# A change to a kernel

A Trainium2 kernel in Tile for eight cores. Each change is traced through the code before it is run; then its result is given, and at the end why.

## The inputs

From the reference program:

~~~python
kernel_name = 'mk_adj_ffn_d1_adj_r2_f2d2fd'
~~~

The reference program's inputs, by name, type and shape, before any split over the cores:

~~~text
x: bfloat16 [10000, 128]
adj: bfloat16 [10000, 10000]
L0_gnn_item_feat: bfloat16 [10000, 128]
L0_gnn_W_item: bfloat16 [128, 128]
L0_gnn_b_item: bfloat16 [128]
L0_gnn_W_user: bfloat16 [128, 128]
L0_gnn_b_user: bfloat16 [128]
L0_ffn_W_ih: bfloat16 [512, 128]
L0_ffn_W_hh: bfloat16 [512, 128]
L0_ffn_b_ih: bfloat16 [512]
L0_ffn_b_hh: bfloat16 [512]
L0_ffn_W_lin: bfloat16 [2, 128]
L0_ffn_b_lin: bfloat16 [2]
L0_ffn_fw_att: bfloat16 [1, 128]
L0_ffn_bw_att: bfloat16 [1, 128]
~~~

## The kernel

This version passes the check below.

~~~python
import numpy as np
import ml_dtypes
import concourse.bass as bass
import concourse.tile as tile
from concourse import mybir
from concourse.expressions_rust import smin
from concourse.replica_groups import get_cc_xor_peer_info
ACT = mybir.ActivationFunctionType
ALU = mybir.AluOpType
BF = mybir.dt.bfloat16
F32 = mybir.dt.float32
U32 = mybir.dt.uint32
L = 20
K = 64
BATCH = [(4, 4)] * 3 + [(2, 2)] * 3 + [(1, 2)] * 2
STARTS = [min(63 * r, 436) for r in range(8)]
FIRST = [0] + [1] * 6 + [63 * 6 + 64 - 436]
TOL = 2.0 ** -6
HB = 8
W = 17
SOFT = 8
GSC = [0.5, 0.5, 1.0, 0.5]
def act(n):
    return 0.055 + 0.00083 * n
def dve(n):
    return 0.07 + 0.00104 * n
def pool(n):
    return 0.12 + 0.0021 * n
class Sched:
    def __init__(self):
        self.free, self.ev, self.res, self.chains = {}, {}, {}, []
        self.end = 0.0
    def add(self, gen, prio, t=0.0):
        c = dict(gen=gen, prio=prio, t=t, eng=None, req=None, dead=False)
        self.chains.append(c)
        self._next(c, None)
    def _next(self, c, val):
        try:
            c["req"] = c["gen"].send(val)
        except StopIteration:
            c["dead"] = True
    def signal(self, key, t=None):
        self.ev[key] = self.end if t is None else t
    def pool(self, name, bufs):
        self.res[name] = dict(bufs=bufs, n=0, rel={})
    def release(self, name, k):
        self.res[name]["rel"][k] = self.end
    def run(self):
        while True:
            self.chains = [c for c in self.chains if not c["dead"]]
            if not self.chains:
                return
            moved = False
            for c in sorted(self.chains, key=lambda c: (-c["prio"], c["t"])):
                while not c["dead"] and c["req"][0] != "op":
                    r = c["req"]
                    if r[0] == "wait":
                        if r[1] not in self.ev:
                            break
                        if self.ev[r[1]] > c["t"]:
                            c["t"], c["eng"] = self.ev[r[1]], None
                        self._next(c, None)
                    else:
                        p = self.res[r[1]]
                        k = p["n"]
                        if k >= p["bufs"] and k - p["bufs"] not in p["rel"]:
                            break
                        if k >= p["bufs"] and p["rel"][k - p["bufs"]] > c["t"]:
                            c["t"], c["eng"] = p["rel"][k - p["bufs"]], None
                        p["n"] += 1
                        self._next(c, (r[2](), k))
                    moved = True
            best = None
            for c in self.chains:
                if c["dead"] or c["req"][0] != "op":
                    continue
                _, eng, cost = c["req"]
                lat = (0.0 if eng == "PE" else 0.127) if c["eng"] == eng else 0.2 if c["eng"] == "PE" else 0.15
                c["s"] = max(c["t"] + lat, self.free.get(eng, 0.0))
                if best is None or c["s"] < best["s"]:
                    best = c
            if best is None:
                if moved:
                    continue
                raise RuntimeError([c["req"][:2] for c in self.chains])
            slack = min(0.3, best["req"][2])
            for c in self.chains:
                if not c["dead"] and c["req"][0] == "op" and c["req"][1] == best["req"][1] and c["prio"] > best["prio"] and c["s"] <= best["s"] + slack:
                    best = c
            _, eng, cost = best["req"]
            self.end = best["s"] + cost
            self.free[eng] = best["t"] = self.end
            best["eng"] = eng
            self._next(best, None)
def op(eng, cost):
    return ("op", eng, cost)
def wait(key):
    return ("wait", key)
def acq(name, make):
    return ("acq", name, make)
def input_shard_spec():
    return {}
def _tables():
    ident = np.eye(128, dtype=np.float32)
    cen = ident - 1.0 / 128
    avg = np.full((128, 128), 1.0 / 128, np.float32)
    core = np.zeros((8, 128), np.float32)
    for r in range(8):
        core[r, 0:8] = (np.arange(8) < r)
        core[r, 8:8 + K] = np.where(np.arange(K) >= FIRST[r], 0.0, -1e30)
    return np.concatenate([ident, cen, avg], 1).astype(ml_dtypes.bfloat16), core
def kernel(tc, ins, outs):
    nc = tc.nc
    out = outs[0]
    V, S, G, PE, SY = nc.vector, nc.scalar, nc.gpsimd, nc.tensor, nc.sync
    sqtab, coretab = _tables()
    t_sq = nc.inline_tensor(sqtab, name="sqtab")
    t_core = nc.inline_tensor(coretab, name="coretab")
    pid = SY.partition_id()
    row0 = SY.snap(smin(pid * 63, 436) * L, min_val=0, max_val=436 * L)
    pidx = SY.snap(pid, min_val=0, max_val=7)
    adjw = ins["adj"][bass.ds(row0, K * L), :]
    from contextlib import ExitStack
    with ExitStack() as es:
        cst = es.enter_context(tc.sbuf_pool(name="cst", bufs=1))
        big = es.enter_context(tc.sbuf_pool(name="big", bufs=1))
        wrk = es.enter_context(tc.sbuf_pool(name="wrk", bufs=2))
        ps_m = es.enter_context(tc.psum_pool(name="ps_m", bufs=2))
        ps_a = es.enter_context(tc.psum_pool(name="ps_a", bufs=2))
        ps_z = es.enter_context(tc.psum_pool(name="ps_z", bufs=2))
        E = mybir.EngineType
        fixed = es.enter_context(ExitStack())
        fixed.enter_context(tc.manual_schedule(engines={E.PE, E.DVE, E.Activation, E.Pool, E.SP}))
        NEWT = V
        pida = G.partition_id()
        pidx2 = G.snap(pida, min_val=0, max_val=7)
        N = L * K
        I32 = mybir.dt.int32
        feat = ins["L0_gnn_item_feat"]
        sq = cst.tile([128, 384], BF, name="sq")
        S.dma_start(out=sq[:], in_=t_sq[:, :])
        wnat = cst.tile([128, 10, 128], BF, name="wnat")
        S.dma_start(out=wnat[:, 0, :], in_=ins["L0_gnn_W_item"][:, :])
        xr = cst.tile([128, 10, 128], BF, name="xr")
        SY.dma_start(out=xr[:], in_=ins["x"][bass.ds(row0, K * L), :].rearrange("(p j) d -> p j d", j=10))
        bi = cst.tile([128, 128], BF, name="bi")
        S.dma_start(out=bi[:], in_=ins["L0_gnn_b_item"][:].partition_broadcast(128))
        Fr = big.tile([128, 40, 256], BF, name="Fr")
        for h in range(4):
            for q in range(4):
                a, b = 10 * h, min(10 * h + 10, 39)
                SY.dma_start(out=Fr[32 * q:32 * q + 32, a:b, :],
                             in_=feat[2500 * q + 64 * a:2500 * q + 64 * b, :].rearrange("(c j s) d -> j c (s d)", j=32, s=2))
        G.memset(Fr[:, 39, :], 0.0)
        for q in range(4):
            G.dma_start(out=Fr[32 * q:32 * q + 2, 39, :],
                        in_=feat[2500 * q + 2496:2500 * q + 2500, :].rearrange("(j s) d -> j (s d)", s=2))
        bu8 = cst.tile([128, 1], BF, name="bu8")
        G.dma_start(out=bu8[:], in_=ins["L0_gnn_b_user"][:].unsqueeze(1))
        zero = cst.tile([128, 512], BF, name="zero")
        V.memset(zero[:], 0.0)
        bcol = cst.tile([128, 8], BF, name="bcol")
        G.dma_start(out=bcol[:, 0:4], in_=ins["L0_ffn_b_ih"][:].rearrange("(j p) -> p j", j=4))
        G.dma_start(out=bcol[:, 4:8], in_=ins["L0_ffn_b_hh"][:].rearrange("(j p) -> p j", j=4))
        late = cst.tile([128, 8], BF, name="late")
        G.dma_start(out=late[:, 0:2], in_=ins["L0_ffn_W_lin"][:, :].rearrange("l h -> h l"))
        G.dma_start(out=late[:, 2:3], in_=ins["L0_ffn_fw_att"][:, :].rearrange("o h -> h o"))
        G.dma_start(out=late[:, 3:4], in_=ins["L0_ffn_bw_att"][:, :].rearrange("o h -> h o"))
        G.dma_start(out=late[:, 4:6], in_=ins["L0_ffn_b_lin"][:].partition_broadcast(128))
        pieces = []
        t0 = 0
        for b, (tb, nf) in enumerate(BATCH):
            nb = 40 // nf
            for f in range(nf):
                pieces.append(dict(b=b, t0=t0, tb=tb, f=f, last=f == nf - 1, blk0=f * nb, nb=nb,
                                   f0=64 * nb * f, f1=min(64 * nb * (f + 1), 2500), w=64 * nb))
            t0 += tb
        def load(p):
            w, tb = p["w"], p["tb"]
            raw = p["raw"]
            rv = raw[:, 0:tb * 2 * w].rearrange("p (t g f) -> p t g f", t=tb, g=2)
            n = p["f1"] - p["f0"]
            if n < w:
                G.memset(rv[:, :, :, n:w], 0.0)
            for q in range(4):
                src = adjw[:, 2500 * q + p["f0"]:2500 * q + p["f1"]].rearrange("(g k t) f -> k t g f", g=2, t=L)
                if tb == 1:
                    SY.dma_start(out=rv[32 * q:32 * q + 32, 0, :, 0:n], in_=src[:, p["t0"]])
                else:
                    for g in range(2):
                        SY.dma_start(out=rv[32 * q:32 * q + 32, :, g, 0:n], in_=src[:, p["t0"]:p["t0"] + tb, g])
        SY.dma_start(out=wnat[:, 1, :], in_=ins["L0_gnn_W_user"][:, :])
        SY.dma_start(out=wnat[:, 2:6, :], in_=ins["L0_ffn_W_ih"][:, :].rearrange("(j p) d -> p j d", p=128))
        SY.dma_start(out=wnat[:, 6:10, :], in_=ins["L0_ffn_W_hh"][:, :].rearrange("(j p) d -> p j d", p=128))
        core = cst.tile([128, 8], F32, name="core")
        G.dma_start(out=core[:], in_=t_core[bass.ds(pidx2, 1), 0:8].squeeze(0).partition_broadcast(128))
        maskf = cst.tile([128, K], F32, name="maskf")
        G.dma_start(out=maskf[:], in_=t_core[bass.ds(pidx2, 1), 8:8 + K].squeeze(0).partition_broadcast(128))
        idb, cen, avg = sq[:, 0:128], sq[:, 128:256], sq[:, 256:384]
        bi4 = cst.tile([128, 512], BF, name="bi4")
        for j in range(4):
            S.copy(bi4[:, 128 * j:128 * j + 128], bi[:])
        idft = cst.tile([128, 128], F32, name="idf")
        G.tensor_copy(idft[:], idb)
        idf = idft[:]
        onf = cst.tile([128, 128], F32, name="onf")
        V.memset(onf[:], 1.0)
        hE = cst.tile([128, K + 1], BF, name="hE")
        V.memset(hE[:], 0.0)
        CE = cst.tile([128, K + 1], F32, name="CE")
        V.memset(CE[:], 0.0)
        wl = cst.tile([128, 2, 128], BF, name="wl")
        V.memset(wl[:], 1.0)
        G1 = [cst.tile([128, 4 * K], F32, name=f"gp{i}") for i in range(2)]
        V.memset(G1[0][:, 3 * K:4 * K], 0.0)
        wT = cst.tile([128, 10, 128], BF, name="wT")
        sd = Sched()
        for nm, b in (("m", 2), ("acc", 2), ("zA", 2), ("zB", 2), ("ft", 3), ("raw", 4), ("rawl", 2), ("tr", 3), ("w", 1)):
            sd.pool(nm, b)
        psm = lambda n, dt=F32: acq("m", lambda: ps_m.tile([128, n], dt, name="m"))
        zt = lambda nm, n: acq(nm, lambda: ps_z.tile([128, n], F32, name=nm))
        for h in range(4):
            sd.signal(("F", h), 13.2 + 2.0 * h)
        hS = big.tile([128, 80, 128], BF, name="hS")
        xT = cst.tile([128, N], BF, name="xT")
        xhu = cst.tile([128, N], BF, name="xhu")
        fts = {}
        def weight(j):
            p, k = yield psm(128, BF)
            yield op("PE", 0.07)
            PE.transpose(p[:], wsub[:, j - 2, :] if 2 <= j < 6 else wnat[:, j, :], idb)
            yield op("Activation", 0.17)
            S.activation(wT[:, j, :], p[:], ACT.Copy, scale=1.0 if j < 2 else GSC[j - 2] if j < 6 else 0.5 * GSC[j - 6])
            sd.release("m", k)
            sd.signal(("w", j))
        def featT(par):
            for c4 in range(par, 20, 2):
                yield wait(("F", c4 // 5))
                ft, kf = yield acq("ft", lambda: wrk.tile([128, 512], BF, name="ft", bufs=3))
                nm = "acc" if par else "m"
                p, k = yield acq(nm, lambda: (ps_a if par else ps_m).tile([128, 512], BF, name=nm))
                yield op("PE", 0.27)
                for j in range(4):
                    bl = c4 * 4 + j
                    PE.transpose(p[:, 128 * j:128 * j + 128], Fr[:, bl // 2, 128 * (bl % 2):128 * (bl % 2) + 128], idb)
                if c4 >= HB and c4 % 4 == 3:
                    yield op("DVE", 0.331)
                    V.tensor_copy(ft[:], p[:])
                else:
                    yield op("Activation", 0.478)
                    S.copy(ft[:], p[:])
                sd.release(nm, k)
                fts[c4] = ft, kf
                sd.signal(("ft", c4))
        def featM(par):
            nm = "zB" if par else "zA"
            yield wait(("w", 0))
            for c4 in range(par, 20, 2):
                yield wait(("ft", c4))
                ft, kf = fts[c4]
                hp, k = yield zt(nm, 512)
                late_ = c4 >= HB
                yield op("PE", 0.54 if late_ else 0.27)
                if late_:
                    PE.matmul(hp[:], avg, bi4[:], start=True, stop=False)
                for j in range(4):
                    PE.matmul(hp[:, 128 * j:128 * j + 128], ft[:, 128 * j:128 * j + 128], wT[:, 0, :], start=not late_, stop=(j == 3 or not late_))
                sd.release("ft", kf)
                o = hS[:, 4 * c4:4 * c4 + 4, :].rearrange("p a d -> p (a d)")
                if late_:
                    yield op("Activation", 0.478)
                    S.copy(o, hp[:])
                else:
                    yield op("DVE", 0.6)
                    V.tensor_tensor(o, hp[:], bi4[:], ALU.add)
                sd.release(nm, k)
                sd.signal(("h", c4))
        vt = cst.tile([128, 4, 10], F32, name="vt")
        mean = cst.tile([128, 10], F32, name="mean")
        xc_ = cst.tile([128, 10, 128], BF, name="xc_")
        x2_ = cst.tile([128, 10, 128], BF, name="x2_")
        wide = lambda a: a.unsqueeze(2).broadcast_to([128, 10, 128])
        def newton(v, y, a, c, cost):
            yield op("DVE", cost)
            V.tensor_scalar(y.bitcast(I32), v.bitcast(I32), -0.5, float(0x5f3759df), ALU.mult, ALU.add)
            for _ in range(2):
                yield op("DVE", cost)
                V.tensor_tensor(a, y, y, ALU.mult)
                yield op("DVE", cost)
                V.scalar_tensor_tensor(c, v, -0.5, a, ALU.mult, ALU.mult)
                yield op("DVE", cost)
                V.scalar_tensor_tensor(y, c, 1.5, y, ALU.add, ALU.mult)
        def stats():
            yield op("DVE", 1.4)
            V.reduce_sum(mean[:], xr[:], axis=mybir.AxisListType.X)
            yield op("DVE", 0.08)
            V.tensor_scalar(mean[:], mean[:], 1.0 / 128, None, ALU.mult)
            yield op("Pool", 2.8)
            G.tensor_tensor(xc_[:], xr[:], wide(mean[:]), ALU.subtract)
            yield op("Pool", 2.8)
            G.tensor_tensor(x2_[:], xc_[:], xc_[:], ALU.mult)
            yield op("DVE", 1.4)
            V.reduce_sum(vt[:, 0, :], x2_[:], axis=mybir.AxisListType.X)
            yield op("DVE", 0.08)
            V.tensor_scalar(vt[:, 0, :], vt[:, 0, :], 1.0 / 128, 1e-5, ALU.mult, ALU.add)
            yield from newton(*(vt[:, i, :] for i in range(4)), 0.08)
            yield op("Pool", 2.8)
            G.tensor_tensor(xc_[:], xc_[:], wide(vt[:, 1, :]), ALU.mult)
            sd.signal("xc")
        def users(src, dst, key):
            for j0 in range(0, 10, 4):
                n = min(4, 10 - j0)
                p, k = yield psm(512, BF)
                yield op("PE", 0.07 * n)
                for j in range(n):
                    PE.transpose(p[:, 128 * j:128 * j + 128], src[:, j0 + j, :], idb)
                for u in range(2):
                    yield op("Activation", act(64 * n))
                    c = K * (10 * u + j0)
                    S.copy(dst[:, c:c + K * n].rearrange("p (j k) -> p j k", k=K),
                           p[:, 0:128 * n].rearrange("p (j k u) -> p u j k", u=2, k=K)[:, u])
                sd.release("m", k)
            sd.signal(key)
        def user_rows():
            yield from users(xr, xT, "xT")
            yield wait("xc")
            yield from users(xc_, xhu, "xhu")
        latef = cst.tile([128, 8], F32, name="latef")
        cc_ = cst.tile([128, 8], F32, name="cc_")
        wsub = cst.tile([128, 4, 128], BF, name="wsub")
        bu = cst.tile([128, 1], F32, name="bu")
        mask = cst.tile([128, K], BF, name="mask")
        dfw = cst.tile([128, 128], BF, name="dfw")
        dinc = cst.tile([128, 128], BF, name="dinc")
        coef = cst.tile([128, 8], F32, name="coef")
        def consts():
            yield op("Pool", 1.3)
            G.tensor_tensor(wsub[:], wnat[:, 2:6, :], wnat[:, 2:6, 127:128].broadcast_to([128, 4, 128]), ALU.subtract)
            yield op("Pool", 0.13)
            G.tensor_tensor(wsub[:, :, 127:128], bcol[:, 0:4].unsqueeze(2), bcol[:, 4:8].unsqueeze(2), ALU.add)
            for j in range(1, 10):
                yield from weight(j)
            sd.signal("w")
            yield op("Pool", 0.1)
            G.tensor_copy(bu[:], bu8[:])
            sd.signal("ind")
            yield op("Pool", 0.2)
            G.tensor_copy(mask[:], maskf[:])
            yield op("Pool", 0.1)
            G.tensor_copy(latef[:, 0:6], late[:, 0:6])
            for o, a, sc in ((0, (4, 5), 2.0), (1, (2, 3), 0.5)):
                yield op("DVE", 0.1)
                V.tensor_scalar(cc_[:, o:o + 1], latef[:, a[0]:a[0] + 1], latef[:, a[1]:a[1] + 1], sc, ALU.subtract, ALU.mult)
            yield op("DVE", 0.1)
            V.tensor_scalar(cc_[:, 2:3], latef[:, 3:4], 0.5, None, ALU.mult)
            yield op("DVE", 0.1)
            V.tensor_scalar(cc_[:, 3:4], latef[:, 2:3], -0.5, None, ALU.mult)
            for i in range(2):
                yield op("DVE", 0.2)
                V.tensor_scalar(wl[:, i, :], wl[:, i, :], latef[:, i:i + 1], [-1.0, 1.0][i], ALU.mult, ALU.mult)
            yield op("DVE", 0.2)
            V.tensor_scalar(dfw[:], idf, cc_[:, 3:4], None, ALU.mult)
            yield op("DVE", 0.2)
            V.tensor_scalar(dinc[:], idf, cc_[:, 1:2], None, ALU.mult)
            yield op("DVE", 0.2)
            V.tensor_scalar(coef[:], core[:], cc_[:, 1:2], cc_[:, 2:3], ALU.mult, ALU.add)
            sd.signal("consts")
        X1p = cst.tile([128, 10, K, 2], BF, name="X1p")
        Hb = cst.tile([128, 10, K, 2], BF, name="Hb")
        W2 = cst.tile([128, 10, K, 2], BF, name="W2")
        In = cst.tile([128, 10, K, 2], BF, name="In")
        tots = cst.tile([128, L], F32, name="tots")
        pre = cst.tile([128, 2], F32, name="pre")
        V.memset(pre[:], 0.0)
        V.memset(tots[:], 0.0)
        late_sum = [cst.tile([128, K], F32, name=f"late_sum{i}") for i in range(L - W)]
        lead = cst.tile([128, K, 2], BF, name="lead")
        G.memset(lead[:], 0.0)
        inr = [cst.tile([128, K], F32, name=f"inr{i}") for i in range(2)]
        def at(tl, t, a=0, b=K):
            return tl[:, t % 10, a:b, t // 10]
        xh = cst.tile([128, N], BF, name="xh")
        G.memset(xh[:], 1.0)
        GA = [cst.tile([128, 128], F32, name=f"ga{i}") for i in range(2)]
        GB = [cst.tile([128, 128], F32, name=f"gb{i}") for i in range(2)]
        hp1 = [cst.tile([128, K], BF, name=f"hp1_{i}") for i in range(2)]
        accs = {}
        def loads():
            T = 22.1
            for i, p in enumerate(pieces):
                nm = "rawl" if p["last"] else "raw"
                p["raw"], p["rk"] = yield acq(nm, lambda: big.tile([128, 5120], BF, name=nm, bufs=2 if p["last"] else 4))
                yield op("SP", 0.0)
                load(p)
                T = max(T, sd.end) + p["tb"] * 64 * 4 * (p["f1"] - p["f0"]) * 2 / 332e3
                sd.signal(("raw", i), T + 1.8)
        def turns():
            unit = 640
            for i, p in enumerate(pieces):
                yield wait(("raw", i))
                p["tr"], p["tk"] = yield acq("tr", lambda: wrk.tile([128, 5120], BF, name="tr", bufs=3))
                for u in range(p["tb"] * p["w"] // unit):
                    yield op("DVE", 0.735)
                    V.transpose(p["tr"][:, 2 * unit * u:2 * unit * (u + 1)].bitcast(U32),
                                p["raw"][:, 2 * unit * u:2 * unit * (u + 1)].bitcast(U32))
                sd.release("rawl" if p["last"] else "raw", p["rk"])
                sd.signal(("tr", i))
        def mms():
            for i, p in enumerate(pieces):
                n = K * p["tb"]
                yield wait(("tr", i))
                if p["f"] == 0:
                    acc, ka = yield acq("acc", lambda: ps_a.tile([128, 256], F32, name="acc"))
                    accs[p["b"]] = acc, ka
                acc, ka = accs[p["b"]]
                tr = p["tr"][:, 0:p["tb"] * 2 * p["w"]].rearrange("p (g f) -> p g f", f=p["w"])
                for c in range(p["nb"]):
                    bl = p["blk0"] + c
                    if i < 4:
                        yield wait(("h", bl // 2))
                    for s in range(2):
                        yield op("PE", 0.131 * n / 256 + 0.004)
                        mv = tr[:, :, 64 * c:64 * c + 64].rearrange("p g (i s) -> p g i s", s=2)[:, :, :, s]
                        PE.matmul(acc[:, 0:n], hS[:, 2 * bl + s, :], mv, start=(p["f"] == 0 and c == 0 and s == 0), stop=False)
                sd.release("tr", p["tk"])
                if p["last"]:
                    yield wait("xhu")
                    yield wait(("w", 1))
                    yield op("PE", 0.131 * n / 256)
                    PE.matmul(acc[:, 0:n], wT[:, 1, :], xhu[:, K * p["t0"]:K * p["t0"] + n], start=False, stop=True)
                    sd.signal(("acc", p["b"]))
        def newton_pool(hv, y, a, m):
            cols = [slice(i, i + 1) for i in range(m)]
            yield op("Pool", 0.15)
            G.tensor_scalar(y.bitcast(I32), hv.bitcast(I32), -0.5, float(0x5f3759df - 2 ** 30 - 2 ** 22), ALU.mult, ALU.add)
            for _ in range(2):
                yield op("Pool", 0.15 * m)
                for c in cols:
                    G.tensor_scalar(a[:, c], y[:, c], y[:, c], hv[:, c], ALU.mult, ALU.mult)
                yield op("Pool", 0.15 * m)
                for c in cols:
                    G.tensor_scalar(y[:, c], a[:, c], 1.5, y[:, c], ALU.add, ALU.mult)
        eps = cst.tile([128, 1], F32, name="eps")
        V.memset(eps[:], -0.5e-5)
        def finish(b):
            tb = BATCH[b][0]
            t0 = sum(x[0] for x in BATCH[:b])
            n = K * tb
            cols = slice(K * t0, K * t0 + n)
            sz = f"{n}"
            yield wait("ind")
            yield wait(("acc", b))
            acc, ka = accs[b]
            rl = wrk.tile([128, n], BF, name="rl" + sz)
            yield op("Activation", act(n))
            S.activation(rl[:], acc[:, 0:n], ACT.Relu, bias=bu[:])
            sd.release("acc", ka)
            sd.add(keep(rl, t0, tb), 1, sd.end)
            xc, k = yield psm(n)
            yield op("PE", 0.131 * n / 128)
            PE.matmul(xc[:], cen, xT[:, cols], start=True, stop=False)
            PE.matmul(xc[:], cen, rl[:], start=False, stop=True)
            s2 = wrk.tile([128, n], BF, name="s2" + sz)
            yield op("Activation", act(n))
            S.activation(s2[:], xc[:], ACT.Square)
            xs = wrk.tile([128, n], F32, name="xs" + sz)
            def centered(k):
                yield op("Activation", act(n))
                S.copy(xs[:], xc[:])
                sd.release("m", k)
                sd.signal(("xs", b))
            sd.add(centered(k), 6, sd.end)
            if n <= 64:
                va, k = yield psm(n)
                yield op("PE", 0.05)
                PE.matmul(va[:], avg, s2[:], start=True, stop=True)
                nt = wrk.tile([128, 4, n], F32, name="ntw")
                v, y, a, c = (nt[:, i, :] for i in range(4))
                yield op("DVE", dve(n))
                V.tensor_scalar(v, va[:], 1e-5, None, ALU.add)
                sd.release("m", k)
                yield from newton(v, y, a, c, dve(n))
                yield wait(("xs", b))
                yield op("DVE", dve(n))
                V.tensor_tensor(xh[0:127, cols], xs[0:127, :], y[0:127, :], ALU.mult)
            else:
                m = n // 128
                va, k = yield psm(m)
                yield op("PE", 0.07 * m)
                for i in range(m):
                    PE.matmul(va[:, i:i + 1], s2[:, 128 * i:128 * i + 128], avg[:, 0:1], start=True, stop=True)
                nt = wrk.tile([128, 3, m], F32, name="nt" + sz)
                hv, y, a = (nt[:, i, :] for i in range(3))
                yield op("Activation", 0.15)
                S.activation(hv, va[:], ACT.Identity, bias=eps[:], scale=-0.5)
                sd.release("m", k)
                yield from newton_pool(hv, y, a, m)
                yb = wrk.tile([128, 2, m], BF, name="yb" + sz)
                yield op("Pool", 0.15)
                G.tensor_copy(yb[:, 0, :], y)
                yield op("Pool", 0.18)
                G.tensor_tensor(yb[:, 1, :], y, yb[:, 0, :], ALU.subtract)
                rs, k = yield psm(n)
                yield op("PE", 0.131 * m)
                for i in range(m):
                    for h in range(2):
                        PE.matmul(rs[:, 128 * i:128 * i + 128], yb[:, h, i:i + 1].broadcast_to([128, 128]), idb, start=(h == 0), stop=(h == 1))
                yield wait(("xs", b))
                yield op("DVE", dve(n))
                V.tensor_tensor(xh[0:127, cols], xs[0:127, :], rs[0:127, :], ALU.mult)
                sd.release("m", k)
            for t in range(t0, t0 + tb):
                sd.signal(("xh", t))
        def keep(rl, t0, tb):
            for t in range(t0, t0 + tb):
                yield op("Pool", 0.27)
                G.tensor_tensor(at(X1p, t), rl[:, K * (t - t0):K * (t - t0) + K], xT[:, K * t:K * t + K], ALU.add)
        zs = {}
        def zpre(ps, nm, o, n):
            yield wait("ind")
            yield wait("w")
            for t in {1: range(W), 2: range(W), 3: range(W, L)}[ps]:
                yield wait(("xh", t))
                if ps == 2:
                    yield wait("p1")
                z, k = yield zt(nm, 4 * n)
                zs[ps, nm, t] = z, k
                for j in range(4):
                    yield op("PE", 0.03 * n / 32)
                    PE.matmul(z[:, j * n:(j + 1) * n], wT[:, 2 + j, :], xh[:, K * t + o:K * t + o + n], start=(j == 0), stop=False, skip_group_check=True)
                sd.signal(("z", ps, nm, t))
        def step(ps, nm, t, n, hprev, g, gn_c, hout):
            yield wait(("z", ps, nm, t))
            z, k = zs[ps, nm, t]
            if hprev is not None:
                yield op("PE", 0.12 * n / 32)
                for j in range(4):
                    PE.matmul(z[:, j * n:(j + 1) * n], wT[:, 6 + j, :], hprev, start=False, stop=(j == 3), skip_group_check=True)
            yield op("Activation", act(3 * n))
            S.activation(g[:, 0:3 * n], z[:, 0:3 * n], ACT.Tanh)
            tend = sd.end
            to = wrk.tile([128, n], F32, name="to" + nm)
            yield op("Activation", act(n))
            S.activation(to[:], z[:, 3 * n:4 * n], ACT.Tanh)
            sd.release(nm, k)
            P = wrk.tile([128, 2 * n], F32, name="P" + nm)
            yield op("DVE", dve(2 * n))
            V.scalar_tensor_tensor(P[:], g[:, 0:2 * n], 1.0, g[:, 2 * n:4 * n], ALU.add, ALU.mult)
            yield op("DVE", dve(n))
            V.scalar_tensor_tensor(gn_c, P[:, n:2 * n], 0.5, P[:, 0:n], ALU.mult, ALU.add)
            sd.signal(("c", ps, nm, t))
            tcn = wrk.tile([128, n], F32, name="tc" + nm)
            yield op("Activation", act(n) + 0.03)
            S.activation(tcn[:], gn_c, ACT.Tanh, scale=0.5)
            yield op("DVE", dve(n))
            V.scalar_tensor_tensor(hout, to[:], 1.0, tcn[:], ALU.add, ALU.mult)
        onb = cst.tile([128, 128], BF, name="onb")
        V.memset(onb[:], 1.0)
        one = cst.tile([128, 1], F32, name="one")
        V.memset(one[:], 1.0)
        half = cst.tile([128, 1], F32, name="half")
        V.memset(half[:], 0.5)
        def soft_step(t, hprev, g, gn_c, hout):
            yield wait(("z", 1, "zA", t))
            z, k = zs[1, "zA", t]
            if hprev is not None:
                yield op("PE", 0.2)
                for j in range(4):
                    PE.matmul(z[:, j * K:(j + 1) * K], wT[:, 6 + j, :], hprev, start=False, stop=(j == 3), skip_group_check=True)
            yield op("Activation", act(192))
            S.activation(g[:, 0:3 * K], z[:, 0:3 * K], ACT.Tanh)
            to = wrk.tile([128, K], F32, name="tozA")
            yield op("Activation", 0.11)
            S.activation(g[:, 0:K], g[:, 0:K], ACT.Identity, bias=one[:])
            yield op("Activation", 0.11)
            S.activation(g[:, K:2 * K], g[:, K:2 * K], ACT.Identity, bias=half[:], scale=half[:])
            yield op("Activation", 0.11)
            S.activation(to[:], z[:, 3 * K:4 * K], ACT.Tanh)
            sd.release("zA", k)
            P = wrk.tile([128, 2 * K], F32, name="PzA")
            yield op("Pool", 0.33)
            G.tensor_tensor(P[:], g[:, 0:2 * K], g[:, 2 * K:4 * K], ALU.mult)
            yield op("Pool", 0.26)
            G.tensor_tensor(gn_c, P[:, 0:K], P[:, K:2 * K], ALU.add)
            tcn = wrk.tile([128, K], F32, name="tczA")
            yield op("Activation", 0.14)
            S.activation(tcn[:], gn_c, ACT.Tanh, scale=0.5)
            yield op("Activation", 0.11)
            S.activation(to[:], to[:], ACT.Identity, bias=one[:])
            yield op("Pool", 0.26)
            G.tensor_tensor(hout, to[:], tcn[:], ALU.mult)
        def pass1():
            for t in range(W):
                hprev = None if t == 0 else hp1[(t + 1) % 2][:]
                cn = G1[(t + 1) % 2][:, 3 * K:4 * K]
                if t < SOFT:
                    yield from soft_step(t, hprev, G1[t % 2], cn, hp1[t % 2][:])
                else:
                    yield from step(1, "zA", t, K, hprev, G1[t % 2], cn, hp1[t % 2][:])
            sd.add(save(cn), 8, sd.end)
            for o, GX in ((0, GA), (32, GB)):
                yield op("DVE", 0.1)
                V.tensor_copy(GX[W % 2][:, 96:128], cn[:, o:o + 32])
            sd.signal("half")
        def pass1_half(nm, GX, o):
            yield wait("half")
            for t in range(W, L):
                hprev = hp1[(W - 1) % 2][:, o:o + 32] if t == W else at(Hb, t - 1, o, o + 32)
                cn = GX[(t + 1) % 2][:, 96:128] if t < L - 1 else CE[:, 1 + o:33 + o]
                ho = at(Hb, t, o, o + 32) if t < L - 1 else hE[:, 1 + o:33 + o]
                yield from step(3, nm, t, 32, hprev, GX[t % 2], cn, ho)
                sd.signal(("h1", nm, t))
        def join():
            yield wait(("h1", "zA", L - 1))
            yield wait(("h1", "zB", L - 1))
            sd.signal("p1")
            yield op("DVE", 0.1)
            V.tensor_copy(GA[0][:, 96:128], CE[:, 0:32])
            yield op("DVE", 0.1)
            V.tensor_copy(GB[0][:, 96:128], CE[:, 32:64])
            sd.signal("p2")
        CF = cst.tile([128, K], F32, name="CF")
        CW = cst.tile([128, K], F32, name="CW")
        def save(c):
            yield op("Pool", 0.26)
            G.tensor_copy(CW[:], c)
        def pass2(nm, GX, o):
            yield wait("p2")
            for t in range(W):
                hprev = hE[:, o:o + 32] if t == 0 else at(Hb, t - 1, o, o + 32)
                gn = GX[(t + 1) % 2][:, 96:128] if t < W - 1 else CF[:, o:o + 32]
                yield from step(2, nm, t, 32, hprev, GX[t % 2], gn, at(Hb, t, o, o + 32))
                sd.signal(("H", nm, t))
        halves = []
        def gate(t, total):
            if not halves:
                halves.append((yield acq("acc", lambda: ps_a.tile([128, 2 * K], F32, name="acc")))[0])
            d = halves[0][:, K * (t % 2):K * (t % 2) + K]
            yield op("PE", 0.15)
            PE.matmul(d, avg, mask[:], start=True, stop=False)
            PE.matmul(d, wl[:, 1, :], at(Hb, t), start=False, stop=False)
            PE.matmul(d, wl[:, 0, :], at(Hb, t), start=False, stop=True)
            sd.signal(("gate", t))
            if t < W - 1:
                yield wait(("c", 2, "zA", t + 1))
                yield wait(("c", 2, "zB", t + 1))
            yield op("DVE", 0.2)
            V.scalar_tensor_tensor(at(W2, t), d, cc_[:, 0:1], at(Hb, t), ALU.is_gt, ALU.mult, accum_out=total)
        def gates():
            yield wait("consts")
            for t in range(W, L):
                yield wait(("h1", "zA", t))
                yield wait(("h1", "zB", t))
                if t == L - 1:
                    yield op("Pool", 0.2)
                    G.tensor_copy(at(Hb, t), hE[:, 1:K + 1])
                yield from gate(t, tots[:, t:t + 1])
                s = late_sum[t - W]
                yield op("Pool", 0.26)
                if t == W:
                    G.tensor_copy(s[:], at(W2, t))
                else:
                    G.tensor_tensor(s[:], late_sum[t - W - 1][:], at(W2, t), ALU.add)
                yield op("Pool", 0.2)
                G.tensor_copy(at(In, t), s[:])
                sd.signal(("In", t))
            for t in range(W):
                yield wait(("H", "zA", t))
                yield wait(("H", "zB", t))
                yield from gate(t, tots[:, t:t + 1] if t < W - 1 else pre[:, 1:2])
                if t == 0:
                    yield op("Pool", 0.2)
                    G.tensor_copy(inr[0][:], at(W2, 0))
                elif t < W - 1:
                    yield op("Pool", 0.26)
                    G.tensor_tensor(inr[t % 2][:], inr[(t + 1) % 2][:], at(W2, t), ALU.add)
                else:
                    yield op("DVE", 0.14)
                    V.tensor_tensor(inr[t % 2][:], inr[(t + 1) % 2][:], at(W2, t), ALU.add)
                sd.signal(("inr", t))
                if t < W - 1:
                    yield op("Pool", 0.2)
                    G.tensor_copy(at(In, t), inr[t % 2][:])
                else:
                    yield op("Activation", 0.11)
                    S.copy(at(In, t), inr[t % 2][:])
                    yield op("Activation", 0.11)
                    S.copy(lead[:, :, 1], inr[t % 2][:])
                    sd.signal("lead")
                sd.signal(("In", t))
                if t == W - 2:
                    yield op("DVE", 0.09)
                    V.reduce_sum(pre[:, 0:1], tots[:], axis=mybir.AxisListType.X)
        GROUPS = [(0, 4), (4, 4), (8, 2)]
        pos = [None] * 3
        sc = cst.tile([128, K], F32, name="sc")
        V.memset(sc[:, 0:1], 0.0)
        pr = lambda tl: tl.rearrange("p k u -> p (k u)")
        def rows():
            yield wait("consts")
            last = W - 11
            for j in list(range(last + 1, 10)) + list(range(last + 1)):
                g = next(i for i, (j0, n) in enumerate(GROUPS) if j0 <= j < j0 + n)
                j0, n = GROUPS[g]
                if last - 1 <= j <= last:
                    yield wait(("gate", W - 1))
                if j <= last:
                    yield wait(("In", 10 + j))
                else:
                    yield wait(("In", j))
                    yield wait(("In", 10 + j))
                first = pos[g] is None
                if first:
                    if j0 < 8:
                        po, _ = yield psm(512)
                    else:
                        po, _ = yield acq("acc", lambda: ps_a.tile([128, 256], F32, name="acc"))
                    pos[g] = po
                o = pos[g][:, 128 * (j - j0):128 * (j - j0) + 128]
                for src, w in ((X1p, idb), (Hb, idb), (W2, dfw[:]), (In, dinc[:])):
                    yield op("PE", 0.07)
                    PE.matmul(o, pr(src[:, j]), w, start=first and src is X1p, stop=False, skip_group_check=True)
            yield wait("lead")
            for j in range(last + 1, 10):
                g = next(i for i, (j0, n) in enumerate(GROUPS) if j0 <= j < j0 + n)
                o = pos[g][:, 128 * (j - GROUPS[g][0]):128 * (j - GROUPS[g][0]) + 128]
                yield op("PE", 0.07)
                PE.matmul(o, pr(lead[:]), dinc[:], start=False, stop=False, skip_group_check=True)
        def totals():
            yield wait(("inr", W - 1))
            last = inr[(W - 1) % 2]
            yield op("DVE", 0.18)
            V.tensor_tensor_scan(sc[:, 1:K], last[:, 0:K - 1], late_sum[-1][:, 0:K - 1], 0.0, ALU.add, ALU.add)
        def serial(far):
            xa = lambda r, h: far[h][:, r, :].rearrange("p (t k) -> p t k", k=K)
            x1a = lambda r, h: far[2 + h][:, r, :].rearrange("p (j k u) -> p j k u", k=K, u=2)
            bases = [wrk.tile([128, 2, 10, K, 2], F32, name=f"base{i}", tag="tr", bufs=3) for i in range(3)]
            bases.append(big.tile([128, 2, 10, K, 2], F32, name="base3", tag="rawl", bufs=2))
            h = wrk.tile([128, 1], BF, name="sh", bufs=1)
            V.memset(h[:], 0.0)
            g = wrk.tile([128, 4], F32, name="sg", bufs=1)
            V.memset(g[:], 0.0)
            run = wrk.tile([128, 1], F32, name="srun", bufs=1)
            V.memset(run[:], 0.0)
            for r in range(8):
                base = bases[r // 2][:, r % 2]
                with tc.For_i(FIRST[r], K, 1) as k:
                    xc = wrk.tile([128, L], BF, name="sxc", bufs=1)
                    x1c = wrk.tile([128, L], BF, name="sx1c", bufs=1)
                    for i in range(2):
                        V.tensor_copy(xc[:, 10 * i:10 * i + 10], xa(r, i)[:, :, bass.ds(k, 1)].rearrange("p t o -> p (t o)"))
                        V.tensor_copy(x1c[:].rearrange("p (u j) -> p j u", u=2)[:, 5 * i:5 * i + 5, :].unsqueeze(2),
                                      x1a(r, i)[:, :, bass.ds(k, 1), :])
                    z = ps_z.tile([128, 4 * L], F32, name="zA")
                    for j in range(4):
                        PE.matmul(z[:, L * j:L * j + L], wT[:, 2 + j, :], xc[:], start=(j == 0), stop=False, skip_group_check=True)
                    zt_ = z[:].rearrange("p (j t) -> p t j", j=4)
                    hc = wrk.tile([128, L], BF, name="shc", bufs=1)
                    for t in range(L):
                        hp = h[:] if t == 0 else hc[:, t - 1:t]
                        for j in range(4):
                            PE.matmul(z[:, L * j + t:L * j + t + 1], wT[:, 6 + j, :], hp, start=False, stop=(j == 3), skip_group_check=True)
                        S.activation(g[:, 0:3], zt_[:, t, 0:3], ACT.Tanh)
                        so = wrk.tile([128, 1], F32, name="so", bufs=1)
                        S.activation(so[:], zt_[:, t, 3:4], ACT.Tanh)
                        sp = wrk.tile([128, 2], F32, name="sp", bufs=1)
                        V.scalar_tensor_tensor(sp[:], g[:, 0:2], 1.0, g[:, 2:4], ALU.add, ALU.mult)
                        V.scalar_tensor_tensor(g[:, 3:4], sp[:, 1:2], 0.5, sp[:, 0:1], ALU.mult, ALU.add)
                        stc = wrk.tile([128, 1], F32, name="stc", bufs=1)
                        S.activation(stc[:], g[:, 3:4], ACT.Tanh, scale=0.5)
                        V.scalar_tensor_tensor(hc[:, t:t + 1], so[:], 1.0, stc[:], ALU.add, ALU.mult)
                    V.tensor_copy(h[:], hc[:, L - 1:L])
                    d = ps_a.tile([128, L], F32, name="acc")
                    PE.matmul(d[:], wl[:, 1, :], hc[:], start=True, stop=False)
                    PE.matmul(d[:], wl[:, 0, :], hc[:], start=False, stop=True)
                    w2 = wrk.tile([128, L], F32, name="sw2", bufs=1)
                    V.scalar_tensor_tensor(w2[:], d[:], cc_[:, 0:1], hc[:], ALU.is_gt, ALU.mult)
                    inc = wrk.tile([128, L], F32, name="sinc", bufs=1)
                    V.tensor_tensor_scan(inc[:], w2[:], w2[:], run[:], ALU.add, ALU.bypass)
                    V.tensor_copy(run[:], inc[:, L - 1:L])
                    b = wrk.tile([128, L], F32, name="sb", bufs=1)
                    V.scalar_tensor_tensor(b[:], w2[:], cc_[:, 3:4], hc[:], ALU.mult, ALU.add)
                    V.scalar_tensor_tensor(b[:], inc[:], cc_[:, 1:2], b[:], ALU.mult, ALU.add)
                    V.tensor_tensor(b[:], b[:], x1c[:], ALU.add)
                    V.tensor_copy(base[:, :, bass.ds(k, 1), :], b[:].rearrange("p (u j) -> p j u", u=2).unsqueeze(2))
            V.tensor_tensor(run[:], run[:], cc_[:, 2:3], ALU.mult)
            for r in range(8):
                base = bases[r // 2][:, r % 2]
                F = FIRST[r]
                V.tensor_scalar(base[:, :, F:K, :], base[:, :, F:K, :], run[:], None, ALU.add)
                for j in range(10):
                    p = ps_m.tile([128, 128], F32, name="m")
                    PE.matmul(p[0:128 - 2 * F, :], base[:, j, F:K, :].rearrange("p k u -> p (k u)"), idf, start=True, stop=True)
                    ob = wrk.tile([128, 128], BF, name="sob")
                    S.copy(ob[0:128 - 2 * F, :], p[0:128 - 2 * F, :])
                    dst = out[(STARTS[r] + F) * L:(STARTS[r] + K) * L, :].rearrange("(p j) d -> p j d", j=10)
                    G.dma_start(out=dst[:, j, :], in_=ob[0:128 - 2 * F, :])
        every = cst.tile([128, 8, 2], F32, name="every")
        oks = cst.tile([128, 8, 2], F32, name="oks")
        ok = cst.tile([128, 2], F32, name="ok")
        V.memset(ok[:], 0.0)
        dd = cst.tile([128, 128], F32, name="dd")
        ces = ExitStack()
        net = {}
        def meet():
            yield wait("p2")
            yield op("Pool", 0.1)
            net["allo"] = big.tile([128, 8, 1280], BF, name="allo", tag="Fr")
            far = [big.tile([128, 8, 640], BF, name=f"far{i}", tag="raw", bufs=4) for i in range(4)]
            net["far"] = far
            cc = ces.enter_context(tc.collective(replica_groups=[list(range(8))], sems=10,
                                                 shared_outs=[every[:], oks[:], net["allo"][:]] + [f[:] for f in far]))
            net["cc"] = cc
            x1f = X1p[:].rearrange("p j k u -> p (j k u)")
            for f, src in zip(far, (xh[:, 0:640], xh[:, 640:1280], x1f[:, 0:640], x1f[:, 640:1280])):
                yield op("Pool", 0.1)
                cc.remote_dma_broadcast_einops(f[:], src, remote_sem=cc.sems[8], repeat="R p f -> S p R f")
            yield op("Pool", 0.1)
            cc.wait_inc(cc.sems[8], 64, acquire=[f[:] for f in far])
        def w0():
            p, k = yield zt("zA", 512)
            yield op("PE", 2.6)
            for _ in range(6):
                PE.matmul(p[:], zero[:, 0:128], zero[:], start=True, stop=True)
            sd.release("zA", k)
            yield from weight(0)
        sd.add(w0(), 5, 10.0)
        sd.add(stats(), 3, 13.0)
        sd.add(loads(), 9, 9.0)
        for par in range(2):
            sd.add(featT(par), 4, 13.0)
            sd.add(featM(par), 4, 13.0)
        sd.add(user_rows(), 2, 14.0)
        sd.add(consts(), 2, 21.0)
        sd.add(turns(), 1)
        sd.add(mms(), 1)
        for b in range(len(BATCH)):
            sd.add(finish(b), 7)
        sd.add(zpre(1, "zA", 0, K), 6)
        sd.add(pass1(), 8)
        for nm, GX, o in (("zA", GA, 0), ("zB", GB, 32)):
            sd.add(zpre(3, nm, o, 32), 6)
            sd.add(pass1_half(nm, GX, o), 8)
        sd.add(join(), 8)
        sd.add(zpre(2, "zA", 0, 32), 5)
        sd.add(zpre(2, "zB", 32, 32), 5)
        sd.add(pass2("zA", GA, 0), 8)
        sd.add(pass2("zB", GB, 32), 8)
        sd.add(gates(), 4)
        sd.add(rows(), 2)
        sd.add(totals(), 7)
        sd.add(meet(), 1)
        sd.run()
        cc, allo = net["cc"], net["allo"]
        cc.remote_dma_broadcast_einops(every[:], pre[:], remote_sem=cc.sems[7], repeat="R p f -> S p R f")
        cc.wait_inc(cc.sems[7], 16, acquire=[every[:]])
        V.tensor_tensor(dd[:, K:2 * K], CF[:], CW[:], ALU.subtract)
        V.tensor_tensor(dd[:, 0:K], at(Hb, W - 1), hp1[(W - 1) % 2][:], ALU.subtract)
        V.scalar_tensor_tensor(dd[:], dd[:], 1.0, dd[:], ALU.mult, ALU.mult)
        mk = cst.tile([128, 8, 2], F32, name="mk")
        st = cst.tile([128, 1], F32, name="st")
        V.scalar_tensor_tensor(mk[:], every[:], 1.0, coef[:].unsqueeze(2).broadcast_to([128, 8, 2]), ALU.mult, ALU.mult, accum_out=st[:])
        hi = cst.tile([128, K, 2], BF, name="hi")
        two = lambda a: a.unsqueeze(2).broadcast_to([128, K, 2])
        V.tensor_scalar(hi[:], two(sc[:]), cc_[:, 1:2], st[:], ALU.mult, ALU.add)
        V.scalar_tensor_tensor(dd[:], dd[:], TOL * TOL, onf[:], ALU.is_le, ALU.mult, accum_out=ok[:, 0:1])
        osb = cst.tile([128, 10, 128], BF, name="osb")
        for g, (_, n) in enumerate(GROUPS):
            PE.matmul(pos[g][:, 0:128 * n], pr(hi[:]), idb.unsqueeze(1).broadcast_to([128, n, 128]), start=False, stop=True, skip_group_check=True)
        for g, eng in ((0, S.copy), (1, V.tensor_copy), (2, S.copy)):
            j0, n = GROUPS[g]
            eng(osb[:, j0:j0 + n, :].rearrange("p j d -> p (j d)"), pos[g][:, 0:128 * n])
        PARTS = [(0, 10)]
        cc.remote_dma_broadcast_einops(oks[:], ok[:], remote_sem=cc.sems[9], repeat="R p f -> S p R f")
        cc.wait_inc(cc.sems[9], 16, acquire=[oks[:]])
        for arm in tc.SwitchCoreId([E.Pool], n=128):
            r = arm.logical % 8
            if r:
                to = get_cc_xor_peer_info(arm.logical, r)
                for a, b in PARTS:
                    cc.remote_dma(allo[:, r, 128 * a:128 * b], osb[:, a:b, :].rearrange("p a d -> p (a d)"), remote_sem=cc.sems[r - 1],
                                  pid=to.peer_pid, routing_id=to.peer_routing_id, dma_engine_mask=to.peer_dma_mask)
            else:
                cc.wait_entry_barrier(synchronizes=[])
                for q in range(1, 8):
                    n = bin(get_cc_xor_peer_info(arm.logical + q, q).peer_dma_mask).count("1")
                    cc.wait_inc(cc.sems[q - 1], len(PARTS) * n, acquire=[allo[:, q, :]])
        V.scalar_tensor_tensor(mk[:, :, 0], oks[:, :, 0], 127.5, onf[:, 0:8], ALU.is_ge, ALU.mult, accum_out=st[:])
        al = ps_m.tile([1, 1], F32, name="m")
        PE.matmul(al[:], st[:], onf[:, 0:1], start=True, stop=True)
        r0 = cst.tile([1, 1], F32, name="r0")
        V.tensor_scalar(r0[:], core[0:1, 0:1], -1.0, 1.0, ALU.mult, ALU.add)
        bad = cst.tile([1, 1], I32, name="bad")
        V.tensor_scalar(bad[:], al[:], 1023.5, r0[:], ALU.is_lt, ALU.mult)
        ces.close()
        with tc.If(pid == 0):
            for r in (0, 1, 2, 4, 5, 6, 3, 7):
                dst = out[STARTS[r] * L:(STARTS[r] + K) * L, :].rearrange("(p j) d -> p (j d)", j=10)
                src = allo[:, r, :] if r else osb[:].rearrange("p a d -> p (a d)")
                for a, b in [(0, 10)] if r else PARTS:
                    SY.dma_start(out=dst[2 * FIRST[r]:128, 128 * a:128 * b], in_=src[2 * FIRST[r]:128, 128 * a:128 * b])
        redo = nc.values_load(bad[0:1, 0:1], min_val=0, max_val=1)
        fixed.close()
        with tc.If(redo != 0):
            serial(net["far"])
~~~

## The check

Each version is built for the chip and then run in the instruction-level simulator with its race detector on. The run must end, and the outputs must be finite and agree with the reference within bounds. A version can fail by a data race, a semaphore race, a deadlock, NaN or inf, wrong values, a read of memory that it has not written, or a refusal by the build. The simulator fills memory that was never written with NaN and refuses most reads of bytes that still belong to an earlier tile. Tile gives a tile its slot at its first write; tiles of one tag take their slots in the order in which the code first writes them, while other ready work may be reordered; a deadlock over slots is found when the kernel is built. The race detector takes semaphore waits and drains, with what follows from them, as order. Queue order serves between TensorE's matmuls and transposes, except in the row-tile case below; on another engine it does not order a compute instruction's write after an earlier compute instruction's read, whatever the distance. It also counts as data races, when nothing orders them, two engines on one PSUM bank and 32-partition quadrant, reads included; two matmuls from different row tiles of one tiling mode into one bank and quadrant; and two Pool instructions in which different Q7 cores both read or both write the same 16 partitions, the cores being counted from each operand's start partition. A wait on an engine's compute instruction covers its earlier compute instructions. Most reads of SBUF or PSUM bytes last written under another tensor's name are refused, padding included.

## Change 1, to the kernel above

~~~diff
--- before.py
+++ after.py
@@ -440,6 +440,13 @@
                 yield op("Pool", 0.15 * m)
                 for c in cols:
                     G.tensor_scalar(y[:, c], a[:, c], 1.5, y[:, c], ALU.add, ALU.mult)
+        onb = cst.tile([128, 128], BF, name="onb")
+        V.memset(onb[:], 1.0)
+        epb = cst.tile([128, K], BF, name="epb")
+        ehi = float(ml_dtypes.bfloat16(1e-5))
+        V.memset(epb[:], 0.0)
+        V.memset(epb[0:1, :], ehi)
+        V.memset(epb[32:33, :], 1e-5 - ehi)
         eps = cst.tile([128, 1], F32, name="eps")
         V.memset(eps[:], -0.5e-5)
         def finish(b):
@@ -472,17 +479,30 @@
             sd.add(centered(k), 6, sd.end)
             if n <= 64:
                 va, k = yield psm(n)
-                yield op("PE", 0.05)
-                PE.matmul(va[:], avg, s2[:], start=True, stop=True)
+                yield op("PE", 0.08)
+                PE.matmul(va[:], onb[:], epb[:], start=True, stop=False)
+                PE.matmul(va[:], avg, s2[:], start=False, stop=True)
                 nt = wrk.tile([128, 4, n], F32, name="ntw")
-                v, y, a, c = (nt[:, i, :] for i in range(4))
+                y, u, a, w = (nt[:, i, :] for i in range(4))
                 yield op("DVE", dve(n))
-                V.tensor_scalar(v, va[:], 1e-5, None, ALU.add)
+                V.tensor_scalar(y.bitcast(I32), va[:].bitcast(I32), -0.5, float(0x5f3759df), ALU.mult, ALU.add)
+                def scaled():
+                    yield wait(("xs", b))
+                    yield op("DVE", dve(n))
+                    V.scalar_tensor_tensor(w, xs[:], -0.3125, y, ALU.mult, ALU.mult)
+                    sd.signal(("w", b))
+                sd.add(scaled(), 6, sd.end)
+                yield op("DVE", dve(n))
+                V.tensor_tensor(a, y, y, ALU.mult)
+                yield op("DVE", dve(n))
+                V.tensor_tensor(u, va[:], a, ALU.mult)
                 sd.release("m", k)
-                yield from newton(v, y, a, c, dve(n))
-                yield wait(("xs", b))
+                for c in (-4.2, 7.0):
+                    yield op("DVE", dve(n))
+                    V.scalar_tensor_tensor(a, u if c < 0 else a, c, u, ALU.add, ALU.mult)
+                yield wait(("w", b))
                 yield op("DVE", dve(n))
-                V.tensor_tensor(xh[0:127, cols], xs[0:127, :], y[0:127, :], ALU.mult)
+                V.scalar_tensor_tensor(xh[0:127, cols], a[0:127, :], -7.0, w[0:127, :], ALU.add, ALU.mult)
             else:
                 m = n // 128
                 va, k = yield psm(m)
@@ -554,8 +574,6 @@
             S.activation(tcn[:], gn_c, ACT.Tanh, scale=0.5)
             yield op("DVE", dve(n))
             V.scalar_tensor_tensor(hout, to[:], 1.0, tcn[:], ALU.add, ALU.mult)
-        onb = cst.tile([128, 128], BF, name="onb")
-        V.memset(onb[:], 1.0)
         one = cst.tile([128, 1], F32, name="one")
         V.memset(one[:], 1.0)
         half = cst.tile([128, 1], F32, name="half")
~~~

### Trace

1. Hunks in order.
 - Hunk 1 moves `onb` (bf16 [128,128] of ones) ahead of `finish`. It adds `epb` (bf16 [128,64]), zero except rows 0 and 32, plus the Python float `ehi`.
 - Hunk 2 rewrites the `n <= 64` branch of `finish`, which serves b = 6 and b = 7 only, since `BATCH` ends in `[(1, 2)] * 2`. It adds a matmul into the `va` PSUM tile (tag m), renames the four slices of `nt` (tag ntw) to `y, u, a, w`, adds a child chain `scaled`, and adds the scheduler key `("w", b)`.
 - Hunk 3 deletes the old `onb` lines.

2. Hunk 1: are the epsilon rows legal and written? `V.memset(epb[:], 0.0)` covers the tile, then partitions 0 and 32 are overwritten by the same engine. Tile tracks the write-after-write overlap. With `onb` as stationary, each output element is the sum of column entries, ehi + (1e-5 − ehi), about 1e-5. Both tiles are written at trace time before any chain runs. That is sound.

3. Does anything still need `onb` at its old place? The only printed reader is the new matmul, and `finish` bodies run inside `sd.run()`, after the definition. Closed.

4. PSUM group on `va`: `PE.matmul(va[:], onb[:], epb[:], start=True, stop=False)`, then `avg, s2` with `start=False`. The Trainium skill's PSUM page says the first matmul clears the bits of its bank and quadrants and later ones accumulate. Both write the same 128 partitions × 64 columns, so the sum is variance + eps.

5. DVE operands: `va[:].bitcast(I32)` is a read of 4-byte PSUM words, and `V.tensor_tensor(u, va[:], a, ALU.mult)` has one PSUM input. The VectorE restriction of one PSUM tensor input is respected. `sd.release("m", k)` follows the last `va` read.

6. Arithmetic: u = v·y². The loop gives a = (u−4.2)u, then a = (a+7)u. The last line gives (a−7)·w with w = −0.3125·x·y. At u = 1: (1−4.2) = −3.2; (−3.2+7) = 3.8; 3.8−7 = −3.2; times −0.3125 is 1. The coefficients are 35/16, −35/16, 21/16 and −5/16, the cubic inverse-root correction. The formula is right provided w holds its value.

7. Question: does `yield wait(("w", b))` really wait for `scaled`? `Sched.ev` is one dictionary. `weight(j)` ends with `sd.signal(("w", j))`, and `consts` runs `for j in range(1, 10): yield from weight(j)`. So keys ("w", 6) and ("w", 7) are set by the weight transposes. `finish` begins with `yield wait("ind")`, and `"ind"` is signalled after that loop. Hence for b = 6 and b = 7 the key is already present, with an old time, and the wait passes at once. The handshake is void.

8. Could the emission order still put `scaled` first? Both run on DVE; `finish` has priority 7 and `scaled` has 6. Take the y operation's end as 0. The cost is dve(64) = 0.07 + 0.0666 = 0.1366.
 - First trip: `finish` (same engine) has s = 0.127. `scaled`, a new chain with `eng=None`, has s ≥ 0.15. `finish` emits `a = y*y`, ending at 0.264.
 - Second trip: `scaled` has s = 0.264 and `finish` 0.264 + 0.127 = 0.391. `best` is `scaled`, with slack min(0.3, 0.1366). The bound is 0.401, and `finish` at 0.391 with higher priority replaces it. It emits u, ending at 0.527.
 - Third and fourth trips repeat: 0.127 < 0.1366 each time, so the two polynomial operations go to `finish`.
 - Last trip: the wait is satisfied, so the final operation competes in the same way and `finish` wins again. It emits `V.scalar_tensor_tensor(xh[0:127, cols], a[0:127, :], -7.0, w[0:127, :], ...)`.

9. Could other DVE traffic reverse that? A priority-8 operation of `pass1` or `pass1_half` just takes the engine, after which `finish` is at most 0.127 behind DVE's free time and still inside the slack. If `turns` (0.735, slack 0.3) or `gates` (0.2) is `best`, `finish` also fits. A low-priority operation cheaper than 0.127 would be needed as `best`. Those in `consts` precede these two batches, which come at the end of a load stream of 25.6 MB (about 77 µs at the modelled rate), and those in `stats` feed `xhu`, which `finish` needs through `("acc", b)`. A late `("xs", b)` only pushes `scaled` later.

10. What does the early read meet? The engines are under `tc.manual_schedule`, so the traced order stands. `nt` got its slot at the write of y. Slices 0, 1 and 2 have been written; slice 3, `w`, has not. Tile can only make a read depend on an earlier traced write; the later write of `w` becomes a write after this read. Each of b = 6 and 7 takes a first use of one of the two "ntw" slots, so no previous data under that tag lies there. The bytes are unwritten and filled with NaN.

11. Consequence: xh columns of t = 18 and 19 would become NaN and feed `zpre(3, ...)` and the hidden states. The read itself comes before that spread. It is no race, since Tile orders the later write after the read, and no deadlock, since `scaled` still runs eventually and nothing needs its signal.

12. Weighing: the epsilon matmul, PSUM reads and polynomial hold. The key collision of `("w", b)` with `("w", j)` makes the final DVE instruction read `w` before its only writer is issued, by the scheduler's fixed arithmetic rather than by chance. The forecast is a read of never-written memory, with NaN in the results as the alternative way for the same fault to be reported.

Verdict before the run: it reads memory that it has not written, or goes out of bounds (chance of passing: 5 in 100).

### Result

The version read memory that it had not written, or went out of bounds.

~~~text
concourse.bass_interp.WorkerFailure: Worker process crashed during simulation: 1 (exit code 1), 2 (exit code 1), 3 (exit code 1), 4 (exit code 1), 5 (exit code 1), 6 (exit code 1), 7 (exit code 1), 8 (exit code 1)
Worker 1 raised RuntimeError: Attempt to read data for sbuf tensor ntw_2039 (id: 217) accessed memory that's uninitialized
(The other workers' errors are in this exception's `raised`, and on stderr.)
~~~

## Trying a fix

Step 7 found this fault: `("w", b)` reuses the weight keys ("w", 6) and ("w", 7). Worker 1's uninitialized sbuf tensor ntw_2039 (id: 217) is the `nt` tile of step 10, read at `w`. A key of its own, at both signal and wait, restores the order.

~~~diff
--- before.py
+++ after.py
@@ -491,5 +491,5 @@
                     yield op("DVE", dve(n))
                     V.scalar_tensor_tensor(w, xs[:], -0.3125, y, ALU.mult, ALU.mult)
-                    sd.signal(("w", b))
+                    sd.signal(("xw", b))
                 sd.add(scaled(), 6, sd.end)
                 yield op("DVE", dve(n))
@@ -501,5 +501,5 @@
                     yield op("DVE", dve(n))
                     V.scalar_tensor_tensor(a, u if c < 0 else a, c, u, ALU.add, ALU.mult)
-                yield wait(("w", b))
+                yield wait(("xw", b))
                 yield op("DVE", dve(n))
                 V.scalar_tensor_tensor(xh[0:127, cols], a[0:127, :], -7.0, w[0:127, :], ALU.add, ALU.mult)
~~~

No other printed line signals ("xw", b), so the final operation is traced only after `scaled` has written `w`. `scaled` waits only for `("xs", b)`, which `centered` signals independently, so no cycle arises. No tile or instruction is added. The remaining risk is a hidden fault in the new epsilon matmul, the PSUM bitcast or the cubic's accuracy; the seed leaves u within about 0.07 of 1, an error near 1e-4, so a pass is likely. Chance of passing: 92 in 100.

The patched version passed the check.

The pass confirms the order: the last DVE instruction is now traced after `scaled` has written `w`; no chip ran the patched version. The patch cures the fault and gives up nothing of the change. Renaming the key in `weight` and its waits would also do. The forecast's "an error near 1e-4" is too high: the first dropped term of the cubic is 35/128 · 0.07⁴, about 7e-6.

## Why change 1 failed

The rule comes from the code: `ev` is one dictionary, so a key whose wait guards a tile must not be in it before the write that the wait guards has been emitted, whoever signals the key. Before the change the branch needed no such key for its own slices, since `newton` wrote and read them in one chain, and `("xs", b)` had one producer.

A chip would be harmed too (not run): the emitted order makes DVE read whatever bytes lie in `w`, and these reach `xh` for t = 18 and 19.

The trace in hindsight. The forecast before the run of change 1 was right. Step 7 decided it, and step 8 showed that priority and slack emit the read first. The recount gives 0.1366 per operation and 25.6 MB at 332e3 bytes per µs, about 77 µs. Step 8's bound of 0.401 is a rounding slip: unrounded it is 0.4001, still above the 0.391 of `finish`, so its conclusion stands. Step 9's placing of the cheap `consts` operations before these batches rests on the modelled timeline, not on a printed run; the result agrees with it. That step also leaves out one cheap low-priority DVE operation, the 0.09 `reduce_sum` in `gates`; it does no harm, because it comes in pass 2, which starts only after `join` and so after both batches have written `xh`. The pass of the patched version bears out in the simulator what steps 2 to 6 said of `epb`, the PSUM group and the cubic.

To carry over. When a change adds a signal and wait to a hand-written scheduler with one shared event dictionary, search every signalled key, loop-generated ones included, for the same tuple, and check that the wait can be met only once the intended write has been emitted.
